# A change to a kernel

A Trainium2 kernel in raw Bass. Each change is traced through the code before it is run; then its result is given, and at the end why.

## The kernel

This version passes the check below. Parts that the changes do not touch are left out, as marked.

~~~python
from contextlib import ExitStack
import concourse.bass as bass
from concourse import mybir
F32 = mybir.dt.float32
F32R = mybir.dt.float32r
BF16 = mybir.dt.bfloat16
I32 = mybir.dt.int32
ALU = mybir.AluOpType
ACT = mybir.ActivationFunctionType
AX = mybir.AxisListType
RED = bass.bass_isa.ReduceOp
P = 128
# ... lines 13 to 15 left out
STRIPS = 4
# ... lines 17 to 19 left out
    N, F = x.shape
    TILES = N // P
    GROUPS = N // ROWS
    FK = F // P
# ... lines 24 to 34 left out
            ident=sb("ident", [P, P]), identb=sb("identb", [P, P], BF16),
# ... lines 36 to 48 left out
def project(nc, dims, x, w, keep, wh_rows, r_row, dsh_row):
    F, TILES, FK, FE = dims["F"], dims["TILES"], dims["FK"], dims["FE"]
    SLOTS = 2
    ident, identb, s_all, d_all = keep["ident"], keep["identb"], keep["s"], keep["d"]
    q_all, f_all, ext, flag, whsum = keep["q"], keep["f"], keep["ext"], keep["flag"], keep["whsum"]
    with ExitStack() as ctx:
# ... lines 55 to 64 left out
        wh = sb("wh", [P, SLOTS, FE])
# ... lines 66 to 69 left out
        bias = sb("bias", [P, 2])
# ... lines 71 to 75 left out
        ps_w = ctx.enter_context(nc.psum_tensor("ps_w", [P, SLOTS, 512], F32))
# ... lines 77 to 106 left out
                def store(i, k):
                    sp.wait_ge(wh_ready, i * SLOTS + k + 1 + SLOTS)
                    sp.dma_start(wh_rows[bass.ds((i * SLOTS + k) * P, P), :], wh[:, k, :]).then_inc(wh_stored[k], 16)
# ... lines 110 to 219 left out
def attend(nc, dims, adj, keep, wh_rows, att_rows, r_row, dsh_row):
    F, TILES, GROUPS, FE, NCH = (dims[k] for k in ("F", "TILES", "GROUPS", "FE", "NCH"))
# ... lines 222 to 226 left out
    identb, ident = keep["identb"], keep["ident"]
    q_all, f_all, flag = keep["q"], keep["f"], keep["flag"]
    with ExitStack() as ctx:
        def sb(name, shape, dt=F32):
            return ctx.enter_context(nc.sbuf_tensor(name, shape, dt))
# ... lines 232 to 244 left out
        acc = ctx.enter_context(nc.psum_tensor("acc", [P, STRIPS, 512], F32))
        turned = ctx.enter_context(nc.psum_tensor("turned", [P, CHUNK, 1024], BF16))
# ... lines 247 to 265 left out
        with nc.Block() as block:
# ... lines 267 to 309 left out
            def _(pe):
                def turn(n, m, k):
                    if k == 0:
                        pe.wait_ge(mask_ready, n + 1)
                    pe.wait_ge(q_made, n * CHUNK + k + 1)
                    for s in range(STRIPS):
                        last = nc.tensor.transpose(turned[:, k, s * P:(s + 1) * P], mask[:, m, s, k * P:(k + 1) * P], identb[:, :])
                    last.then_inc(turn_done, 1)
                def products(n, c, g, k, first=False, final=False):
# ... lines 319 to 330 left out
                    for s in range(STRIPS):
                        cols = slice(s * P, (s + 1) * P)
                        last = nc.tensor.matmul(acc[:, s, 0:FE], q_lo[:, k, cols], g_hi[:, bass.ds(j, 1), :].rearrange("p a f -> p (a f)"),
# ... lines 334 to 385 left out
            def _(act):
# ... lines 387 to 400 left out
                def body(base, g_out=None):
                    for k in range(BODY):
                        high_part(base + k, k)
                        if g_out is not None and k == 3:
                            evacuate(g_out)
# ... lines 406 to 422 left out
def split_parts(nc, dims, keep, wh_rows, g_hi, g_lo, adj_sb):
    TILES, FE = dims["TILES"], dims["FE"]
    f_all = keep["f"]
    SLOTS, PER = 2, 4
    with ExitStack() as ctx:
# ... lines 428 to 438 left out
        with nc.Block() as block:
# ... lines 440 to 448 left out
            def _(act):
                with act.Fori(0, STEPS) as i:
                    for k in range(SLOTS):
                        act.wait_ge(rows_in[k], i * 16 + 16)
                        for t in range(PER):
                            tile = i * (SLOTS * PER) + (k * PER + t)
                            nc.scalar.activation(g_hi[:, bass.ds(tile, 1), :].rearrange("p a f -> p (a f)"), slot(k)[:, t, :], ACT.Copy,
                                                 scale=f_all[:, bass.ds(tile, 1)]).then_inc(hi_made, 1)
# ... lines 457 to 468 left out
def slow_path(nc, dims, adj, keep, wh_rows, att_rows, dsh_row, sem, sb, buf, acc, turned):
    F, TILES, FE = dims["F"], dims["TILES"], dims["FE"]
    W = CHUNK * P
    C = dims["N"] // W
    ident, s_all, ext = keep["ident"], keep["s"], keep["ext"]
# ... lines 474 to 479 left out
    mx = sb("sl_mx", [P, C])
    row = sb("sl_row", [P, 6])
    in1, in2, stored = sem("sl_in1"), sem("sl_in2"), sem("sl_stored")
# ... lines 483 to 486 left out
    turn, wt_done, prod = sem("sl_turn"), sem("sl_wt_done"), sem("sl_prod")
# ... lines 488 to 517 left out
    def tensor(pe):
        with pe.Fori(0, TILES) as t:
            with pe.Fori(0, C) as c:
                n = t * C + c
                pe.wait_ge(pick2, n + 1)
                for k in range(CHUNK):
                    last = nc.tensor.transpose(ps_t[:, k * P:(k + 1) * P], picked[:, k * P:(k + 1) * P], ident[:, :])
                last.then_inc(turn, 1)
                pe.wait_ge(wt_done, n + 1)
                for k in range(CHUNK):
                    last = nc.tensor.matmul(acc[:, 0, 0:FE], wt[:, k * P:(k + 1) * P], whc[:, k, :],
# ... lines 529 to 535 left out
    def vector(dve):
# ... lines 537 to 539 left out
        with dve.Fori(0, TILES) as t:
            with dve.Fori(0, C) as c:
                dve.wait_ge(in1, (t * C + c) * 32 + 32)
                neighbours(dsh, pick1, t * C + c + 1)
                nc.vector.tensor_reduce(mx[:, bass.ds(c, 1)], picked, AX.X, ALU.max).then_inc(max_done, 1)
            def step(i, ins):
                ins.then_inc(row_step, 1)
                dve.wait_ge(row_step, t * 6 + (i + 7))
# ... lines 548 to 555 left out
            dve.wait_ge(stored, t * 16 + 16)
            nc.vector.memset(total, 0.0).then_inc(zeroed, 1)
            with dve.Fori(0, C) as c:
                n = t * C + c
                dve.wait_ge(in2, n * 48 + 48)
                nc.vector.tensor_scalar(z, dsh, row[:, 0:1], row[:, 3:4], ALU.add, ALU.min).then_inc(z_done, 1)
                dve.wait_ge(z_done, n + 1)
                nc.vector.scalar_tensor_tensor(out=lz, in0=z, scalar=SLOPE, in1=z, op0=ALU.mult, op1=ALU.max).then_inc(lz_done, 1)
                dve.wait_ge(ex_done, n + 1)
                neighbours(ex, pick2, n + 1)
                dve.wait_ge(turn, n + 1)
# ... lines 567 to 570 left out
                nc.vector.tensor_tensor(total, total, acc[:, 0, 0:FE], ALU.add).then_inc(add_done, 1)
    return dict(sync=sync, pool=pool, tensor=tensor, scalar=scalar, vector=vector)
def fuse(nc, dims, x, w, keep, wh_rows, att_rows, out):
    F, TILES, GROUPS, FE, FK, N = (dims[k] for k in ("F", "TILES", "GROUPS", "FE", "FK", "N"))
    S = w["abp_w"].shape[0]
    DI = w["fe1_w"].shape[1]
    G1 = w["g1_w"].shape[1]
    ident, whsum = keep["ident"], keep["whsum"]
# ... lines 579 to 588 left out
    with ExitStack() as ctx:
        def sb(name, shape, dt=F32):
            return ctx.enter_context(nc.sbuf_tensor(name, shape, dt))
# ... lines 592 to 595 left out
        vec = {n: sb(n + "_bc", [P, w[n].shape[0]]) for n in spread}
        cpw = sb("cpw_bc", [P, S])
        cpb1 = sb("cpb1", [P, 1])
        d2 = sb("d2", [P, 1])
        half = sb("minus_half", [P, 1])
        prepare(nc, w, mats, bias_of, bias_at, NB, LO_ROW, hi, lo, brow, ones, vec, cpw, cpb1, d2, half)
        def rows(name, width, dt=F32):
            return sb(name, [P, STRIPS, width], dt)
        wh, xr, num = rows("wh_in", FE), rows("x_in", F), rows("att_in", FE)
        wht_hi, wht_lo = rows("wht_hi", F, F32R), rows("wht_lo", F, F32R)
        vt_hi, vt_lo = rows("vt_hi", DI, F32R), rows("vt_lo", DI, F32R)
        abt_hi, abt_lo = rows("abt_hi", S, F32R), rows("abt_lo", S, F32R)
        v, th = rows("v", DI), rows("th", DI)
        ab, e = rows("ab", S), rows("e", S)
        hs0 = rows("hs0", F)
        ha, hs, he, fused = rows("ha", F), rows("hs", F), rows("he", F), rows("fused", F)
        tg = rows("tg", F)
        cj = rows("cj", S)
        st = {n: rows("st_" + n, 6) for n in ("fe", "g", "f", "o")}
        mv = {n: rows("mv_" + n, 2) for n in ("fe", "g", "f", "o")}
        ve = {n: rows("ve_" + n, 3) for n in ("fe", "g", "f", "o")}
        sc = rows("sc", 8)
        ps = ctx.enter_context(nc.psum_tensor("ps", [P, 8, 512], F32))
        steps = ["in_wh", "in_x", "in_att",
# ... lines 620 to 623 left out
                 "t_g", "hi_g", "lo_g", "g2", "tg", "dl", "hh", "m", "f", "f_st", "f_mv", "f_ve", "f_rs", "f_nm", "f_xh", "f_g", "f_n", "y",
                 "o_st", "o_mv", "o_ve", "o_rs", "o_nm", "o_out", "settled", "stored"]
        dma_steps = ("in_wh", "in_x", "in_att", "stored")
        sems = {n: ctx.enter_context(nc.semaphore("fu_" + n)) for n in steps if n not in dma_steps}
        for n in dma_steps:
            for s in range(STRIPS):
                sems[n, s] = ctx.enter_context(nc.semaphore(f"fu_{n}{s}"))
        class Strip:
            def __init__(self, eng, g, s):
                self.eng, self.g, self.s = eng, g, s
            def need(self, *names):
                for n in names:
                    if n in dma_steps:
                        self.eng.wait_ge(sems[n, self.s], self.g * 16 + 32)
                    else:
                        self.eng.wait_ge(sems[n], self.g * STRIPS + (self.s + 1 + STRIPS))
            def free(self, *names):
                for n in names:
                    if n in dma_steps:
                        self.eng.wait_ge(sems[n, self.s], self.g * 16 + 16)
                    else:
                        self.eng.wait_ge(sems[n], self.g * STRIPS + (self.s + 1))
            def settle(self):
                self.eng.sem_inc(sems["settled"], 1)
            def done(self, name, ins):
                if name in dma_steps:
                    ins.then_inc(sems[name, self.s], 16)
                else:
                    ins.then_inc(sems[name], 1)
        with nc.Block() as block:
            @block.sync
            def _(sp):
                for n in steps:
                    if n in dma_steps:
                        for s in range(STRIPS):
                            sp.sem_inc(sems[n, s], 16)
                    else:
                        sp.sem_inc(sems[n], STRIPS)
        xg = x.rearrange("(g s p) f -> g s p f", s=STRIPS, p=P)
        whg = wh_rows.rearrange("(g s p) f -> g s p f", s=STRIPS, p=P)
        attg = att_rows.rearrange("(g s p) f -> g s p f", s=STRIPS, p=P)
        outg = out.rearrange("(g s p) f -> g s p f", s=STRIPS, p=P)
        with nc.Block() as block:
            @block.sync
            def _(sp):
                with sp.Fori(0, GROUPS) as g:
                    for s in range(STRIPS):
                        k = Strip(sp, g, s)
                        k.free("hs0", "t_wh")
                        k.done("in_wh", sp.dma_start(wh[:, s, :], whg[bass.ds(g, 1), s].rearrange("g p f -> (g p) f")))
                    for s in range(STRIPS):
                        k = Strip(sp, g, s)
                        k.free("hn", "wr")
                        k.done("in_att", sp.dma_start(num[:, s, :], attg[bass.ds(g, 1), s].rearrange("g p f -> (g p) f")))
                    for s in range(STRIPS):
# ... lines 679 to 698 stand in the diff
                        nc.tensor.matmul(o, a_hi, hi[mat][:, i, c0:c1], start=False, stop=False)
# ... lines 700 to 819 stand in the diff
            def _(pool):
                def inverse_std(k, n):
                    k.need(n + "_mv")
                    k.settle()
                    k.done(n + "_ve", nc.gpsimd.tensor_scalar(ve[n][:, k.s, 0:1], mv[n][:, k.s, 1:2], EPS, None, ALU.add))
                    k.need(n + "_ve")
                    k.done(n + "_rs", nc.gpsimd.tensor_tensor(ve[n][:, k.s, 1:2], ve[n][:, k.s, 0:1], half[:, :], ALU.pow))
                    k.need(n + "_rs")
# ... lines 828 to 954 stand in the diff
    with ExitStack() as ctx:
        def sb(name, shape, dt=F32):
            return ctx.enter_context(nc.sbuf_tensor(name, shape, dt))
        def sem(name):
            return ctx.enter_context(nc.semaphore(name))
        raw = sb("raw", [P, SLOTS, WIDE])
        braw = sb("braw", [LO_ROW + 1, NB])
        bhi = sb("bhi", [LO_ROW + 1, NB], F32R)
        small = sb("small", [P, 2])
        araw = sb("araw", [LO_ROW + 1, cpw.shape[1]])
        raw_in = [sem(f"wp_raw_in{k}") for k in range(SLOTS)]
        vec_in = sem("wp_vec_in")
        bias_in = sem("wp_bias_in")
        cleared = sem("wp_cleared")
        hi_made = sem("wp_hi_made")
        lo_made = sem("wp_lo_made")
        bias_hi = sem("wp_bias_hi")
        summed = sem("wp_summed")
        done = sem("wp_done")
        S = cpw.shape[1]
        DT = bias_at["W_bcdt"] + 2 * S
        n_vec = len(vec) + 3
        n_bias = 2 * len(mats) + 2
        with nc.Block() as block:
            @block.sync
            def _(sp):
                for i, (n, (m, k, c)) in enumerate(mats.items()):
                    if i >= SLOTS:
                        sp.wait_ge(lo_made, i - SLOTS + 1)
                    sp.dma_start(raw[:, i % SLOTS, 0:k * c].rearrange("p (k c) -> p k c", k=k),
                                 m.rearrange("(k p) c -> p k c", p=P)).then_inc(raw_in[i % SLOTS], 16)
            @block.scalar
            def _(act):
# ... lines 988 to 994 left out
                for n, t in vec.items():
                    act.dma_start(t[:, :], w[n].partition_broadcast(P)).then_inc(vec_in, 16)
                act.dma_start(cpw[:, :], w["cp_w"].rearrange("s o -> (s o)").partition_broadcast(P)).then_inc(vec_in, 16)
                act.dma_start(small[:, 0:1], w["cp_b"].partition_broadcast(P)).then_inc(vec_in, 16)
                act.dma_start(small[:, 1:2], w["D"].partition_broadcast(P)).then_inc(vec_in, 16)
                for i, (n, (m, k, c)) in enumerate(mats.items()):
                    act.wait_ge(raw_in[i % SLOTS], 16 * (i // SLOTS + 1))
                    nc.scalar.copy(hi[n][:, :, :].rearrange("p k c -> p (k c)"), raw[:, i % SLOTS, 0:k * c]).then_inc(hi_made, 1)
                act.wait_ge(summed, 2)
                act.wait_ge(cleared, 1)
                nc.scalar.copy(brow[0:1, :], braw[0:1, :]).then_inc(bias_hi, 1)
                nc.scalar.copy(bhi[LO_ROW:LO_ROW + 1, :], braw[LO_ROW:LO_ROW + 1, :]).then_inc(bias_hi, 1)
# ... lines 1007 to 1011 left out
            def _(dve):
                nc.vector.memset(ones[:, :].bitcast(F32), 1.0).then_inc(done, 1)
                for i, (n, (m, k, c)) in enumerate(mats.items()):
                    dve.wait_ge(hi_made, i + 1)
                    nc.vector.tensor_tensor(lo[n][:, :, :].rearrange("p k c -> p (k c)"), raw[:, i % SLOTS, 0:k * c],
                                            hi[n][:, :, :].rearrange("p k c -> p (k c)").bitcast(F32), ALU.subtract).then_inc(lo_made, 1)
                dve.wait_ge(bias_in, 16 * n_bias)
                for r in (0, LO_ROW):
                    nc.vector.tensor_tensor(braw[r:r + 1, DT:DT + S], braw[r:r + 1, DT:DT + S], araw[r:r + 1, :], ALU.add).then_inc(summed, 1)
                dve.wait_ge(vec_in, 16 * n_vec)
                nc.vector.tensor_scalar(cpb1[:, :], small[:, 0:1], 1.0, None, ALU.add).then_inc(done, 1)
                nc.vector.tensor_scalar(d2[:, :], small[:, 1:2], 2.0, None, ALU.mult).then_inc(done, 1)
                dve.wait_ge(bias_hi, 2)
                nc.vector.tensor_tensor(brow[LO_ROW:LO_ROW + 1, :], braw[LO_ROW:LO_ROW + 1, :], bhi[LO_ROW:LO_ROW + 1, :].bitcast(F32),
                                        ALU.subtract).then_inc(done, 1)
# ... lines 1027 to 1044 left out
~~~

## The check

Each version is built for the chip and then run in the instruction-level simulator with its race detector on. The run must end, and the outputs must be finite and agree with the reference within bounds. A version can fail by a data race, a semaphore race, a deadlock, NaN or inf, wrong values, a read of memory that it has not written, or a refusal by the build. The simulator fills memory that was never written with NaN and refuses most reads of bytes that still belong to an earlier tile. The race detector takes semaphore waits and drains, with what follows from them, as order. Queue order serves between TensorE's matmuls and transposes, except in the row-tile case below; on another engine it does not order a compute instruction's write after an earlier compute instruction's read, whatever the distance. It also counts as data races, when nothing orders them, two engines on one PSUM bank and 32-partition quadrant, reads included; two matmuls from different row tiles of one tiling mode into one bank and quadrant; and two Pool instructions in which different Q7 cores both read or both write the same 16 partitions, the cores being counted from each operand's start partition. A wait on an engine's compute instruction covers its earlier compute instructions. Most reads of SBUF or PSUM bytes last written under another tensor's name are refused, padding included.

## Change 1, to the kernel above

~~~diff
--- before.py
+++ after.py
@@ -679,20 +679,22 @@
                         k = Strip(sp, g, s)
                         k.free("y")
                         k.done("in_x", sp.dma_start(xr[:, s, :], xg[bass.ds(g, 1), s].rearrange("g p f -> (g p) f")))
+            half_of = dict(t_wh=0, fe1=1, bc=0, t_fe=1, fe2=0, t_ab=1, abp=0, t_hs0=1, hz_h=0, hz_z=1, t_u=0, out=1,
+                           t_co=0, g1=1, t_g=0, g2=1)
+            def bank(name, k):
+                return ps[:, half_of[name] * STRIPS + k.s, :]
+            def blocks(t, k, n):
+                return [t[:, k.s, i * P:(i + 1) * P] for i in range(n)]
             @block.tensor
             def _(pe):
-                place = {n: i for i, n in enumerate(
-                    ("t_wh", "fe1", "bc", "t_ab", "abp", "t_fe", "fe2", "t_hs0", "hz_h", "hz_z", "t_u", "out", "t_co", "g1", "t_g", "g2"))}
-                def bank(name, s):
-                    return ps[:, place[name] % 2 * STRIPS + s, :]
-                def turn(k, name, blocks):
-                    for i, b in enumerate(blocks):
-                        last = nc.tensor.transpose(bank(name, k.s)[:, i * P:(i + 1) * P], b, ident[:, :])
+                def turn(k, name, parts):
+                    for i, b in enumerate(parts):
+                        last = nc.tensor.transpose(bank(name, k)[:, i * P:(i + 1) * P], b, ident[:, :])
                     k.done(name, last)
                 def product(k, name, mat, left_hi, left_lo, c0=0, c1=None):
                     _, nk, nc_ = mats[mat]
                     c1 = nc_ if c1 is None else c1
-                    o = bank(name, k.s)[:, 0:c1 - c0]
+                    o = bank(name, k)[:, 0:c1 - c0]
                     nc.tensor.matmul(o, ones[:, :], brow[:, bias_at[mat] + c0:bias_at[mat] + c1], start=True, stop=False)
                     for i in range(nk):
                         a_hi, a_lo = left_hi[:, k.s, i * P:(i + 1) * P], left_lo[:, k.s, i * P:(i + 1) * P]
@@ -700,120 +702,143 @@
                         nc.tensor.matmul(o, a_hi, lo[mat][:, i, c0:c1], start=False, stop=False)
                         last = nc.tensor.matmul(o, a_lo, hi[mat][:, i, c0:c1], start=False, stop=i == nk - 1)
                     k.done(name, last)
+                def t_wh(k):
+                    k.need("in_wh")
+                    k.free("lo_g")
+                    turn(k, "t_wh", blocks(wh, k, FK))
+                def fe1(k):
+                    k.need("lo_wh")
+                    k.free("tg")
+                    product(k, "fe1", "fe1_w", wht_hi, wht_lo)
+                def bc(k):
+                    product(k, "bc", "W_bcdt", wht_hi, wht_lo)
+                def t_fe(k):
+                    k.need("fe_v")
+                    turn(k, "t_fe", blocks(v, k, DI // P))
+                def fe2(k):
+                    k.need("lo_fe", "ab")
+                    product(k, "fe2", "fe2_w", vt_hi, vt_lo)
+                def t_ab(k):
+                    turn(k, "t_ab", [ab[:, k.s, :]])
+                def abp(k):
+                    k.need("lo_ab", "he")
+                    product(k, "abp", "abp_w", abt_hi, abt_lo)
+                def t_hs0(k):
+                    k.need("hs0")
+                    turn(k, "t_hs0", blocks(hs0, k, FK))
+                def hz(k):
+                    k.need("lo_hs0")
+                    product(k, "hz_h", "W_hz", wht_hi, wht_lo, 0, DI)
+                    product(k, "hz_z", "W_hz", wht_hi, wht_lo, DI, 2 * DI)
+                def t_u(k):
+                    k.need("u")
+                    turn(k, "t_u", blocks(v, k, DI // P))
+                def out_(k):
+                    k.need("lo_u")
+                    product(k, "out", "out_w", vt_hi, vt_lo)
+                def t_co(k):
+                    k.need("hs", "ha")
+                    turn(k, "t_co", blocks(ha, k, FK) + blocks(hs, k, FK))
+                def g1(k):
+                    k.need("lo_co")
+                    product(k, "g1", "g1_w", vt_hi, vt_lo)
+                def t_g(k):
+                    k.need("g_v")
+                    turn(k, "t_g", blocks(v, k, G1 // P))
+                def g2(k):
+                    k.need("lo_g")
+                    product(k, "g2", "g2_w", vt_hi, vt_lo)
                 with pe.Fori(0, GROUPS) as g:
-                    strips = [Strip(pe, g, s) for s in range(STRIPS)]
-                    for k in strips:
-                        k.need("in_wh")
-                        k.free("lo_g")
-                        turn(k, "t_wh", [wh[:, k.s, i * P:(i + 1) * P] for i in range(FK)])
-                    for k in strips:
-                        k.need("lo_wh")
-                        k.free("tg")
-                        product(k, "fe1", "fe1_w", wht_hi, wht_lo)
-                    for k in strips:
-                        product(k, "bc", "W_bcdt", wht_hi, wht_lo)
-                    for k in strips:
-                        k.need("ab", "fe_xh")
-                        turn(k, "t_ab", [ab[:, k.s, :]])
-                    for k in strips:
-                        k.need("lo_ab")
-                        product(k, "abp", "abp_w", abt_hi, abt_lo)
-                    for k in strips:
-                        k.need("fe_v")
-                        turn(k, "t_fe", [v[:, k.s, i * P:(i + 1) * P] for i in range(DI // P)])
-                    for k in strips:
-                        k.need("lo_fe", "hs0")
-                        product(k, "fe2", "fe2_w", vt_hi, vt_lo)
-                    for k in strips:
-                        turn(k, "t_hs0", [hs0[:, k.s, i * P:(i + 1) * P] for i in range(FK)])
-                    for k in strips:
-                        k.need("lo_hs0", "he")
-                        product(k, "hz_h", "W_hz", wht_hi, wht_lo, 0, DI)
-                    for k in strips:
-                        product(k, "hz_z", "W_hz", wht_hi, wht_lo, DI, 2 * DI)
-                    for k in strips:
-                        k.need("u")
-                        turn(k, "t_u", [v[:, k.s, i * P:(i + 1) * P] for i in range(DI // P)])
-                    for k in strips:
-                        k.need("lo_u")
-                        product(k, "out", "out_w", vt_hi, vt_lo)
-                    for k in strips:
-                        k.need("hs", "ha")
-                        turn(k, "t_co", [t[:, k.s, i * P:(i + 1) * P] for t in (ha, hs) for i in range(FK)])
-                    for k in strips:
-                        k.need("lo_co")
-                        product(k, "g1", "g1_w", vt_hi, vt_lo)
-                    for k in strips:
-                        k.need("g_v")
-                        turn(k, "t_g", [v[:, k.s, i * P:(i + 1) * P] for i in range(G1 // P)])
-                    for k in strips:
-                        k.need("lo_g")
-                        product(k, "g2", "g2_w", vt_hi, vt_lo)
-            def bank_of(i, s):
-                return ps[:, i % 2 * STRIPS + s, :]
+                    a, b, c, d = (Strip(pe, g, s) for s in range(STRIPS))
+                    t_wh(a), t_wh(b), fe1(a), t_wh(c), fe1(b), t_wh(d), fe1(c), fe1(d)
+                    bc(a), bc(b), bc(c), t_fe(a), bc(d), t_fe(b)
+                    fe2(a), t_ab(a), t_fe(c), fe2(b), t_ab(b), t_fe(d), abp(a), fe2(c), t_ab(c), abp(b)
+                    t_hs0(a), fe2(d), t_ab(d), abp(c), t_hs0(b)
+                    hz(a), abp(d), t_hs0(c), hz(b), t_hs0(d), hz(c), t_u(a), hz(d), t_u(b)
+                    out_(a), t_u(c), out_(b), t_u(d), out_(c), t_co(a), out_(d), t_co(b)
+                    g1(a), t_co(c), g1(b), t_co(d), g1(c), t_g(a), g1(d)
+                    g2(a), t_g(b), g2(b), t_g(c), g2(c), t_g(d), g2(d)
             @block.scalar
             def _(act):
-                def high(k, name, src_step, dst, src, width, scale=1.0):
-                    k.need(src_step)
-                    k.done(name, nc.scalar.activation(dst[:, k.s, 0:width], src[:, 0:width], ACT.Copy, scale=scale))
-                with act.Fori(0, GROUPS) as g:
-                    strips = [Strip(act, g, s) for s in range(STRIPS)]
-                    for k in strips:
-                        k.free("hz_z")
-                        high(k, "hi_wh", "t_wh", wht_hi, bank_of(0, k.s), F)
-                    for k in strips:
-                        k.need("fe_nm")
-                        k.done("fe_xh", nc.scalar.activation(v[:, k.s, :], bank_of(1, k.s), ACT.Identity,
-                                                             scale=ve["fe"][:, k.s, 1:2], bias=ve["fe"][:, k.s, 2:3]))
-                    for k in strips:
-                        k.need("mx")
-                        k.done("e", nc.scalar.activation(e[:, k.s, :], bank_of(2, k.s)[:, 2 * S:3 * S], ACT.Exp,
-                                                         bias=sc[:, k.s, 0:1], accum_out=sc[:, k.s, 1:2]))
-                    for k in strips:
-                        high(k, "hi_ab", "t_ab", abt_hi, bank_of(3, k.s), S)
-                    for k in strips:
-                        k.need("fe_n")
-                        k.done("fe_th", nc.scalar.activation(th[:, k.s, :], v[:, k.s, :], ACT.Tanh, scale=0.5))
-                    for k in strips:
-                        high(k, "hi_fe", "t_fe", vt_hi, bank_of(5, k.s), DI, 0.5)
-                    for k in strips:
-                        high(k, "hi_hs0", "t_hs0", wht_hi, bank_of(7, k.s), F)
-                    for k in strips:
-                        k.need("fe2")
-                        k.done("he", nc.scalar.copy(he[:, k.s, :], bank_of(6, k.s)[:, 0:F]))
-                    for k in strips:
-                        k.need("hz_z", "fe_v")
-                        k.done("z_th", nc.scalar.activation(th[:, k.s, :], bank_of(9, k.s), ACT.Tanh, scale=0.5))
-                    for k in strips:
-                        k.need("fe2")
-                        high(k, "hi_u", "t_u", vt_hi, bank_of(10, k.s), DI, 0.5)
-                    for k in strips:
-                        k.need("out", "c1")
-                        k.done("hs", nc.scalar.activation(hs[:, k.s, :], bank_of(11, k.s)[:, 0:F], ACT.Copy, scale=sc[:, k.s, 4:5]))
-                    for k in strips:
-                        high(k, "hi_co", "t_co", vt_hi, bank_of(12, k.s), G1)
-                    for k in strips:
-                        k.need("g_nm")
-                        k.done("g_xh", nc.scalar.activation(v[:, k.s, :], bank_of(13, k.s), ACT.Identity,
-                                                            scale=ve["g"][:, k.s, 1:2], bias=ve["g"][:, k.s, 2:3]))
-                    for k in strips:
-                        k.need("g_n")
-                        k.done("g_th", nc.scalar.activation(th[:, k.s, :], v[:, k.s, :], ACT.Tanh, scale=0.5))
-                    for k in strips:
-                        high(k, "hi_g", "t_g", vt_hi, bank_of(14, k.s), G1, 0.5)
-                    for k in strips:
-                        k.need("g2")
-                        k.done("tg", nc.scalar.activation(tg[:, k.s, :], bank_of(15, k.s)[:, 0:F], ACT.Tanh, scale=0.5))
-                    for k in strips:
-                        k.need("f_nm")
-                        k.done("f_xh", nc.scalar.activation(fused[:, k.s, :], fused[:, k.s, :], ACT.Identity,
-                                                            scale=ve["f"][:, k.s, 1:2], bias=ve["f"][:, k.s, 2:3]))
-                    for k in strips:
-                        k.need("o_nm")
-                        k.done("o_out", nc.scalar.activation(fused[:, k.s, :], fused[:, k.s, :], ACT.Identity,
-                                                             scale=ve["o"][:, k.s, 1:2], bias=ve["o"][:, k.s, 2:3]))
-                        k.need("o_out")
-                        k.done("stored", act.dma_start(outg[bass.ds(g, 1), k.s].rearrange("g p f -> (g p) f"), fused[:, k.s, :]))
+                def high(k, name, dst, width, scale=1.0):
+                    k.need("t_" + name)
+                    k.done("hi_" + name, nc.scalar.activation(dst[:, k.s, 0:width], bank("t_" + name, k)[:, 0:width], ACT.Copy, scale=scale))
+                def normal(k, n, dst, src):
+                    k.need(n + "_nm")
+                    k.done({"fe": "fe_xh", "g": "g_xh", "f": "f_xh", "o": "o_out"}[n],
+                           nc.scalar.activation(dst, src, ACT.Identity, scale=ve[n][:, k.s, 1:2], bias=ve[n][:, k.s, 2:3]))
+                def hi_wh(k):
+                    k.free("hz_z")
+                    high(k, "wh", wht_hi, F)
+                def fe_xh(k):
+                    k.free("t_g")
+                    normal(k, "fe", v[:, k.s, :], bank("fe1", k))
+                def e_(k):
+                    k.need("mx")
+                    k.done("e", nc.scalar.activation(e[:, k.s, :], bank("bc", k)[:, 2 * S:3 * S], ACT.Exp,
+                                                     bias=sc[:, k.s, 0:1], accum_out=sc[:, k.s, 1:2]))
+                def fe_th(k):
+                    k.need("fe_n")
+                    k.done("fe_th", nc.scalar.activation(th[:, k.s, :], v[:, k.s, :], ACT.Tanh, scale=0.5))
+                def hi_fe(k):
+                    k.free("g2")
+                    high(k, "fe", vt_hi, DI, 0.5)
+                def hi_ab(k):
+                    high(k, "ab", abt_hi, S)
+                def he_(k):
+                    k.need("fe2")
+                    k.free("f")
+                    k.done("he", nc.scalar.copy(he[:, k.s, :], bank("fe2", k)[:, 0:F]))
+                def hi_hs0(k):
+                    high(k, "hs0", wht_hi, F)
+                def z_th(k):
+                    k.need("hz_z", "fe_v")
+                    k.done("z_th", nc.scalar.activation(th[:, k.s, :], bank("hz_z", k), ACT.Tanh, scale=0.5))
+                def hi_u(k):
+                    high(k, "u", vt_hi, DI, 0.5)
+                def hs_(k):
+                    k.need("out", "c1")
+                    k.done("hs", nc.scalar.activation(hs[:, k.s, :], bank("out", k)[:, 0:F], ACT.Copy, scale=sc[:, k.s, 4:5]))
+                def hi_co(k):
+                    high(k, "co", vt_hi, G1)
+                def g_xh(k):
+                    normal(k, "g", v[:, k.s, :], bank("g1", k))
+                def g_th(k):
+                    k.need("g_n")
+                    k.done("g_th", nc.scalar.activation(th[:, k.s, :], v[:, k.s, :], ACT.Tanh, scale=0.5))
+                def hi_g(k):
+                    high(k, "g", vt_hi, G1, 0.5)
+                def tg_(k):
+                    k.need("g2")
+                    k.free("m")
+                    k.done("tg", nc.scalar.activation(tg[:, k.s, :], bank("g2", k)[:, 0:F], ACT.Tanh, scale=0.5))
+                def f_xh(k):
+                    normal(k, "f", fused[:, k.s, :], fused[:, k.s, :])
+                def store(k):
+                    normal(k, "o", fused[:, k.s, :], fused[:, k.s, :])
+                    k.need("o_out")
+                    k.done("stored", act.dma_start(outg[bass.ds(k.g, 1), k.s].rearrange("g p f -> (g p) f"), fused[:, k.s, :]))
+                def body(g, tail):
+                    a, b, c, d = (Strip(act, g, s) for s in range(STRIPS))
+                    prev = [Strip(act, g - 1, s) for s in range(STRIPS)]
+                    def last(step, i):
+                        if tail:
+                            step(prev[i])
+                    hi_wh(a), hi_wh(b), hi_wh(c), hi_wh(d)
+                    fe_xh(a), fe_xh(b), fe_xh(c), fe_th(a), fe_xh(d)
+                    e_(a), fe_th(b), e_(b), last(f_xh, 0), fe_th(c), e_(c), hi_fe(a), fe_th(d), e_(d), last(f_xh, 1)
+                    hi_fe(b), he_(a), hi_ab(a), hi_fe(c), he_(b), hi_ab(b), hi_fe(d), he_(c), hi_ab(c), hi_hs0(a)
+                    he_(d), hi_ab(d), hi_hs0(b), z_th(a), hi_hs0(c), last(f_xh, 2), z_th(b), hi_hs0(d), last(f_xh, 3), z_th(c), hi_u(a), z_th(d), hi_u(b)
+                    hs_(a), hi_u(c), last(store, 0), hs_(b), hi_u(d), last(store, 1), hs_(c), hi_co(a), last(store, 2), hs_(d), hi_co(b), last(store, 3)
+                    hi_co(c), g_xh(a), hi_co(d), g_th(a), g_xh(b), g_th(b), g_xh(c), hi_g(a), g_th(c), g_xh(d)
+                    hi_g(b), tg_(a), g_th(d), hi_g(c), tg_(b), hi_g(d), tg_(c), tg_(d)
+                body(0, False)
+                with act.Fori(1, GROUPS) as g:
+                    body(g, True)
+                for s in range(STRIPS):
+                    f_xh(Strip(act, GROUPS - 1, s))
+                for s in range(STRIPS):
+                    store(Strip(act, GROUPS - 1, s))
                 for s in range(STRIPS):
                     act.wait_ge(sems["stored", s], 16 * (GROUPS + 1))
             @block.gpsimd
@@ -828,127 +853,181 @@
                     k.settle()
                     k.done(n + "_nm", nc.gpsimd.tensor_scalar(ve[n][:, k.s, 2:3], mv[n][:, k.s, 0:1], ve[n][:, k.s, 1:2], -1.0,
                                                               ALU.mult, ALU.mult))
-                with pool.Fori(0, GROUPS) as g:
-                    strips = [Strip(pool, g, s) for s in range(STRIPS)]
-                    for k in strips:
-                        inverse_std(k, "fe")
-                    for k in strips:
-                        inverse_std(k, "g")
-                    for k in strips:
-                        k.need("hs", "ha", "he")
-                        k.done("dl", nc.gpsimd.tensor_tensor(ha[:, k.s, :], ha[:, k.s, :], hs[:, k.s, :], ALU.subtract))
-                        k.done("hh", nc.gpsimd.tensor_tensor(he[:, k.s, :], he[:, k.s, :], hs[:, k.s, :], ALU.add))
-                    for k in strips:
+                def fe_n(k):
+                    k.need("fe_g")
+                    k.done("fe_n", nc.gpsimd.tensor_tensor(v[:, k.s, :], v[:, k.s, :], vec["fe_ln_b"][:, :], ALU.add))
+                def f_n(k):
+                    k.need("f_g")
+                    k.done("f_n", nc.gpsimd.tensor_tensor(fused[:, k.s, :], fused[:, k.s, :], vec["ln_b"][:, :], ALU.add))
+                def y(k):
+                    k.need("f_n", "in_x")
+                    k.done("y", nc.gpsimd.tensor_tensor(fused[:, k.s, :], fused[:, k.s, :], xr[:, k.s, :], ALU.add))
+                def differences(k):
+                    k.need("hs", "ha", "he", "t_co")
+                    k.done("dl", nc.gpsimd.tensor_tensor(ha[:, k.s, :], ha[:, k.s, :], hs[:, k.s, :], ALU.subtract))
+                    k.done("hh", nc.gpsimd.tensor_tensor(he[:, k.s, :], he[:, k.s, :], hs[:, k.s, :], ALU.add))
+                def body(g, tail):
+                    a, b, c, d = (Strip(pool, g, s) for s in range(STRIPS))
+                    prev = [Strip(pool, g - 1, s) for s in range(STRIPS)] if tail else []
+                    inverse_std(a, "fe"), inverse_std(b, "fe"), fe_n(a), inverse_std(c, "fe"), fe_n(b), inverse_std(d, "fe"), fe_n(c), fe_n(d)
+                    for k in prev:
                         inverse_std(k, "f")
-                    for k in strips:
+                    for k in prev:
+                        f_n(k), y(k)
+                    for k in prev:
                         inverse_std(k, "o")
+                    differences(a), differences(b)
+                    inverse_std(a, "g"), differences(c), inverse_std(b, "g"), differences(d), inverse_std(c, "g"), inverse_std(d, "g")
+                body(0, False)
+                with pool.Fori(1, GROUPS) as g:
+                    body(g, True)
+                prev = [Strip(pool, GROUPS - 1, s) for s in range(STRIPS)]
+                for k in prev:
+                    inverse_std(k, "f")
+                for k in prev:
+                    f_n(k), y(k)
+                for k in prev:
+                    inverse_std(k, "o")
             @block.vector
             def _(dve):
-                def low(k, name, hi_step, dst, src, hi_t, width, scale=1.0):
-                    k.need(hi_step)
-                    k.done(name, nc.vector.scalar_tensor_tensor(out=dst[:, k.s, 0:width], in0=src[:, 0:width], scalar=scale,
-                                                                in1=hi_t[:, k.s, 0:width].bitcast(F32), op0=ALU.mult, op1=ALU.subtract))
-                def moments(strips, n, src):
-                    for k in strips:
-                        k.need({"fe": "fe1", "g": "g1", "f": "f", "o": "y"}[n])
-                        k.done(n + "_st", nc.vector.bn_stats(st[n][:, k.s, :], src(k)))
-                    for k in strips:
-                        k.need(n + "_st")
-                        k.settle()
-                        k.done(n + "_mv", nc.vector.bn_aggr(mv[n][:, k.s, :], st[n][:, k.s, :]))
-                def scale_shift(strips, n, t, gain, shift):
-                    for k in strips:
-                        k.need(n + "_xh")
-                        k.done(n + "_g", nc.vector.tensor_tensor(t[:, k.s, :], t[:, k.s, :], vec[gain][:, :], ALU.mult))
-                    for k in strips:
-                        k.need(n + "_g")
-                        k.done(n + "_n", nc.vector.tensor_tensor(t[:, k.s, :], t[:, k.s, :], vec[shift][:, :], ALU.add))
-                def twice_silu(strips, n):
-                    for k in strips:
-                        k.need(n + "_th")
-                        k.done(n + "_v", nc.vector.scalar_tensor_tensor(out=v[:, k.s, :], in0=th[:, k.s, :], scalar=1.0, in1=v[:, k.s, :],
-                                                                        op0=ALU.add, op1=ALU.mult))
-                with dve.Fori(0, GROUPS) as g:
-                    strips = [Strip(dve, g, s) for s in range(STRIPS)]
-                    for k in strips:
-                        low(k, "lo_wh", "hi_wh", wht_lo, bank_of(0, k.s), wht_hi, F)
-                    moments(strips, "fe", lambda k: bank_of(1, k.s))
-                    for k in strips:
-                        k.need("bc")
-                        k.done("mx", nc.vector.tensor_reduce(sc[:, k.s, 0:1], bank_of(2, k.s)[:, 2 * S:3 * S], AX.X, ALU.max, negate=True))
-                    scale_shift(strips, "fe", v, "fe_ln_g", "fe_ln_b")
-                    for k in strips:
-                        k.need("e")
-                        k.done("es", nc.vector.reciprocal(sc[:, k.s, 2:3], sc[:, k.s, 1:2]))
-                    for k in strips:
-                        k.free("cd")
-                        k.done("cd", nc.vector.scalar_tensor_tensor(out=cj[:, k.s, :], in0=bank_of(2, k.s)[:, S:2 * S], scalar=1.0, in1=cpw[:, :],
-                                                                    op0=ALU.mult, op1=ALU.mult, accum_out=sc[:, k.s, 3:4]))
-                    for k in strips:
-                        k.need("es")
-                        k.done("ab", nc.vector.scalar_tensor_tensor(out=ab[:, k.s, :], in0=e[:, k.s, :], scalar=sc[:, k.s, 2:3],
-                                                                    in1=bank_of(2, k.s)[:, 0:S], op0=ALU.mult, op1=ALU.mult))
-                    for k in strips:
-                        k.need("cd")
-                        k.done("c1", nc.vector.tensor_tensor(sc[:, k.s, 4:5], sc[:, k.s, 3:4], cpb1[:, :], ALU.add))
-                    for k in strips:
-                        low(k, "lo_ab", "hi_ab", abt_lo, bank_of(3, k.s), abt_hi, S)
-                    twice_silu(strips, "fe")
-                    for k in strips:
-                        k.need("abp")
-                        k.done("hs0", nc.vector.tensor_tensor(hs0[:, k.s, :], bank_of(4, k.s)[:, 0:F], wh[:, k.s, 0:F], ALU.mult))
-                    for k in strips:
-                        low(k, "lo_fe", "hi_fe", vt_lo, bank_of(5, k.s), vt_hi, DI, 0.5)
-                    for k in strips:
-                        low(k, "lo_hs0", "hi_hs0", wht_lo, bank_of(7, k.s), wht_hi, F)
-                    for k in strips:
+                def low(k, name, dst, hi_t, width, scale=1.0):
+                    k.need("hi_" + name)
+                    k.done("lo_" + name, nc.vector.scalar_tensor_tensor(
+                        out=dst[:, k.s, 0:width], in0=bank("t_" + name, k)[:, 0:width], scalar=scale,
+                        in1=hi_t[:, k.s, 0:width].bitcast(F32), op0=ALU.mult, op1=ALU.subtract))
+                def moments(k, n, made, src):
+                    k.need(made)
+                    k.done(n + "_st", nc.vector.bn_stats(st[n][:, k.s, :], src))
+                def mean_var(k, n):
+                    k.need(n + "_st")
+                    k.settle()
+                    k.done(n + "_mv", nc.vector.bn_aggr(mv[n][:, k.s, :], st[n][:, k.s, :]))
+                def gain(k, n, t, by):
+                    k.need(n + "_xh")
+                    k.done(n + "_g", nc.vector.tensor_tensor(t[:, k.s, :], t[:, k.s, :], vec[by][:, :], ALU.mult))
+                def twice_silu(k, n):
+                    k.need(n + "_th")
+                    k.done(n + "_v", nc.vector.scalar_tensor_tensor(out=v[:, k.s, :], in0=th[:, k.s, :], scalar=1.0, in1=v[:, k.s, :],
+                                                                    op0=ALU.add, op1=ALU.mult))
+                def lo_wh(k):
+                    low(k, "wh", wht_lo, wht_hi, F)
+                def fe_st(k):
+                    moments(k, "fe", "fe1", bank("fe1", k))
+                def fe_mv(k):
+                    mean_var(k, "fe")
+                def fe_g(k):
+                    gain(k, "fe", v, "fe_ln_g")
+                def mx(k):
+                    k.need("bc")
+                    k.done("mx", nc.vector.tensor_reduce(sc[:, k.s, 0:1], bank("bc", k)[:, 2 * S:3 * S], AX.X, ALU.max, negate=True))
+                def c_dot(k):
+                    k.need("e")
+                    k.free("cd")
+                    k.done("cd", nc.vector.scalar_tensor_tensor(out=cj[:, k.s, :], in0=bank("bc", k)[:, S:2 * S], scalar=1.0, in1=cpw[:, :],
+                                                                op0=ALU.mult, op1=ALU.mult, accum_out=sc[:, k.s, 3:4]))
+                def ab_(k):
+                    k.done("es", nc.vector.reciprocal(sc[:, k.s, 2:3], sc[:, k.s, 1:2]))
+                    k.need("es")
+                    k.done("ab", nc.vector.scalar_tensor_tensor(out=ab[:, k.s, :], in0=e[:, k.s, :], scalar=sc[:, k.s, 2:3],
+                                                                in1=bank("bc", k)[:, 0:S], op0=ALU.mult, op1=ALU.mult))
+                def c1(k):
+                    k.need("cd")
+                    k.done("c1", nc.vector.tensor_tensor(sc[:, k.s, 4:5], sc[:, k.s, 3:4], cpb1[:, :], ALU.add))
+                def fe_v(k):
+                    twice_silu(k, "fe")
+                def lo_fe(k):
+                    low(k, "fe", vt_lo, vt_hi, DI, 0.5)
+                def lo_ab(k):
+                    low(k, "ab", abt_lo, abt_hi, S)
+                def hs0_(k):
+                    k.need("abp")
+                    k.done("hs0", nc.vector.tensor_tensor(hs0[:, k.s, :], bank("abp", k)[:, 0:F], wh[:, k.s, 0:F], ALU.mult))
+                def lo_hs0(k):
+                    low(k, "hs0", wht_lo, wht_hi, F)
+                def attention(ks):
+                    for k in ks:
                         k.need("in_att")
                         k.done("nn", nc.vector.tensor_scalar(sc[:, k.s, 5:6], num[:, k.s, F:F + 1], 0.0, None, ALU.is_equal))
-                    for k in strips:
+                    for k in ks:
                         k.need("nn")
                         k.done("ws", nc.vector.scalar_tensor_tensor(out=sc[:, k.s, 6:7], in0=sc[:, k.s, 5:6], scalar=float(N),
                                                                     in1=num[:, k.s, F:F + 1], op0=ALU.mult, op1=ALU.add))
-                    for k in strips:
+                    for k in ks:
                         k.need("ws")
                         k.done("wr", nc.vector.reciprocal(sc[:, k.s, 7:8], sc[:, k.s, 6:7]))
-                    for k in strips:
+                    for k in ks:
                         k.done("hn", nc.vector.scalar_tensor_tensor(out=ha[:, k.s, :], in0=whsum[:, :], scalar=sc[:, k.s, 5:6],
                                                                     in1=num[:, k.s, 0:F], op0=ALU.mult, op1=ALU.add))
-                    for k in strips:
+                    for k in ks:
                         k.need("wr", "hn")
                         k.done("ha", nc.vector.tensor_scalar(ha[:, k.s, :], ha[:, k.s, :], sc[:, k.s, 7:8], None, ALU.mult))
-                    for k in strips:
-                        k.need("z_th")
-                        k.done("w", nc.vector.scalar_tensor_tensor(out=v[:, k.s, :], in0=th[:, k.s, :], scalar=1.0, in1=bank_of(9, k.s),
-                                                                   op0=ALU.add, op1=ALU.mult))
-                    for k in strips:
-                        k.need("w")
-                        k.done("u", nc.vector.scalar_tensor_tensor(out=v[:, k.s, :], in0=v[:, k.s, :], scalar=d2[:, :], in1=bank_of(8, k.s),
-                                                                   op0=ALU.add, op1=ALU.mult))
-                    for k in strips:
-                        low(k, "lo_u", "hi_u", vt_lo, bank_of(10, k.s), vt_hi, DI, 0.5)
-                    for k in strips:
-                        low(k, "lo_co", "hi_co", vt_lo, bank_of(12, k.s), vt_hi, G1)
-                    moments(strips, "g", lambda k: bank_of(13, k.s))
-                    scale_shift(strips, "g", v, "g_ln_g", "g_ln_b")
-                    twice_silu(strips, "g")
-                    for k in strips:
-                        low(k, "lo_g", "hi_g", vt_lo, bank_of(14, k.s), vt_hi, G1, 0.5)
-                    for k in strips:
-                        k.need("tg", "dl")
-                        k.done("m", nc.vector.scalar_tensor_tensor(out=tg[:, k.s, :], in0=tg[:, k.s, :], scalar=1.0, in1=ha[:, k.s, :],
-                                                                   op0=ALU.add, op1=ALU.mult))
-                    for k in strips:
-                        k.need("m", "hh")
-                        k.free("stored")
-                        k.done("f", nc.vector.scalar_tensor_tensor(out=fused[:, k.s, :], in0=tg[:, k.s, :], scalar=0.5, in1=he[:, k.s, :],
-                                                                   op0=ALU.mult, op1=ALU.add))
-                    moments(strips, "f", lambda k: fused[:, k.s, :])
-                    scale_shift(strips, "f", fused, "ln_g", "ln_b")
-                    for k in strips:
-                        k.need("f_n", "in_x")
-                        k.done("y", nc.vector.tensor_tensor(fused[:, k.s, :], fused[:, k.s, :], xr[:, k.s, :], ALU.add))
-                    moments(strips, "o", lambda k: fused[:, k.s, :])
+                def u_(k):
+                    k.need("z_th")
+                    k.done("w", nc.vector.scalar_tensor_tensor(out=v[:, k.s, :], in0=th[:, k.s, :], scalar=1.0, in1=bank("hz_z", k),
+                                                               op0=ALU.add, op1=ALU.mult))
+                    k.need("w")
+                    k.done("u", nc.vector.scalar_tensor_tensor(out=v[:, k.s, :], in0=v[:, k.s, :], scalar=d2[:, :], in1=bank("hz_h", k),
+                                                               op0=ALU.add, op1=ALU.mult))
+                def lo_u(k):
+                    low(k, "u", vt_lo, vt_hi, DI, 0.5)
+                def lo_co(k):
+                    low(k, "co", vt_lo, vt_hi, G1)
+                def g_st(k):
+                    moments(k, "g", "g1", bank("g1", k))
+                def g_mv(k):
+                    mean_var(k, "g")
+                def g_gn(k):
+                    gain(k, "g", v, "g_ln_g")
+                    k.need("g_g")
+                    k.done("g_n", nc.vector.tensor_tensor(v[:, k.s, :], v[:, k.s, :], vec["g_ln_b"][:, :], ALU.add))
+                def g_v(k):
+                    twice_silu(k, "g")
+                def lo_g(k):
+                    low(k, "g", vt_lo, vt_hi, G1, 0.5)
+                def m(k):
+                    k.need("tg", "dl")
+                    k.done("m", nc.vector.scalar_tensor_tensor(out=tg[:, k.s, :], in0=tg[:, k.s, :], scalar=1.0, in1=ha[:, k.s, :],
+                                                               op0=ALU.add, op1=ALU.mult))
+                def f(k):
+                    k.need("m", "hh")
+                    k.free("stored")
+                    k.done("f", nc.vector.scalar_tensor_tensor(out=fused[:, k.s, :], in0=tg[:, k.s, :], scalar=0.5, in1=he[:, k.s, :],
+                                                               op0=ALU.mult, op1=ALU.add))
+                def f_st(k):
+                    moments(k, "f", "f", fused[:, k.s, :])
+                def f_mv(k):
+                    mean_var(k, "f")
+                def f_g(k):
+                    gain(k, "f", fused, "ln_g")
+                def o_st(k):
+                    moments(k, "o", "y", fused[:, k.s, :])
+                def o_mv(k):
+                    mean_var(k, "o")
+                def body(g, tail):
+                    a, b, c, d = (Strip(dve, g, s) for s in range(STRIPS))
+                    prev = [Strip(dve, g - 1, s) for s in range(STRIPS)]
+                    def last(step, *of):
+                        for i in of if tail else ():
+                            step(prev[i])
+                    lo_wh(a), lo_wh(b), last(m, 0), lo_wh(c), last(m, 1), lo_wh(d)
+                    fe_st(a), fe_mv(a), last(m, 2), fe_st(b), fe_mv(b), fe_g(a), fe_st(c), fe_mv(c), fe_g(b), last(m, 3)
+                    fe_st(d), fe_mv(d), fe_g(c), mx(a), last(f, 0), fe_g(d), mx(b), last(f, 1), last(f_st, 0), c_dot(a), ab_(a)
+                    mx(c), fe_v(a), last(f, 2), last(f_st, 1), last(f_mv, 0, 1), c_dot(b), ab_(b), fe_v(b), last(f, 3), mx(d), lo_fe(a)
+                    c_dot(c), ab_(c), fe_v(c), lo_fe(b), lo_ab(a), c_dot(d), ab_(d), fe_v(d), lo_fe(c), lo_ab(b), hs0_(a), last(f_st, 2, 3), last(f_mv, 2, 3), lo_fe(d)
+                    lo_ab(c), hs0_(b), lo_hs0(a), lo_ab(d), hs0_(c), lo_hs0(b), hs0_(d), lo_hs0(c), lo_hs0(d)
+                    c1(a), c1(b), c1(c), c1(d)
+                    last(f_g, 0, 1), u_(a), last(f_g, 2, 3), u_(b), lo_u(a), attention([a, b]), u_(c), lo_u(b), u_(d)
+                    lo_u(c), attention([c, d]), lo_u(d), last(o_st, 0), last(o_mv, 0), lo_co(a), last(o_st, 1), last(o_mv, 1), lo_co(b), lo_co(c)
+                    last(o_st, 2), last(o_mv, 2), g_st(a), g_mv(a), lo_co(d), last(o_st, 3), last(o_mv, 3)
+                    g_gn(a), g_st(b), g_mv(b), g_v(a), g_gn(b), g_st(c), g_mv(c), g_v(b), lo_g(a), g_gn(c), g_st(d), g_mv(d), g_v(c), lo_g(b), g_gn(d)
+                    g_v(d), lo_g(c), lo_g(d)
+                body(0, False)
+                with dve.Fori(1, GROUPS) as g:
+                    body(g, True)
+                prev = [Strip(dve, GROUPS - 1, s) for s in range(STRIPS)]
+                for step in (m, f, f_st, f_mv, f_g, o_st, o_mv):
+                    for k in prev:
+                        step(k)
 def prepare(nc, w, mats, bias_of, bias_at, NB, LO_ROW, hi, lo, brow, ones, vec, cpw, cpb1, d2, half):
     WIDE = max(k * c for _, k, c in mats.values())
     SLOTS = 2
~~~

### Trace

1. Hunks in order.
 - PSUM map: `half_of` replaces `place`; each strip has bank s (half 0) and bank 4+s (half 1) of `ps`. `t_fe`/`fe2` now come before `t_ab`/`abp`.
 - TensorE: the per-step loops over four strips become one skewed list per group. The needs change: `fe2` needs `lo_fe`, `ab`; `abp` needs `lo_ab`, `he`.
 - ScalarE: skewed list with `body(0, False)`, `Fori(1, GROUPS)` and a closing tail; `f_xh` and `store` of group g-1 run inside group g.
 - GpSimd: takes over `fe_n`, `f_n`, `y`; `differences` also needs `t_co`; `f` and `o` normalisation is delayed by one group.
 - VectorE: skewed list; `m`, `f`, `f_st`, `f_mv`, `f_g`, `o_st`, `o_mv` are delayed by one group; `attention` runs on two strips at a time.

2. Semaphore arithmetic. Each compute semaphore starts at STRIPS = 4. Group g, strip s brings it to 4g+s+5, which is `need`; `free` waits for 4g+s+1, the previous group's value. This requires every step to be issued a, b, c, d by one engine. The lists keep that order, e.g. `last(f_mv, 0, 1)` then `last(f_mv, 2, 3)`, and `attention([a, b])` then `([c, d])`. `fe_n`, `f_n` and `y` each have one incrementing engine after the block that preloads them. Counting is sound.

3. PSUM half 0, per strip: t_wh, bc, fe2, abp, hz_h, t_u, t_co, t_g. Does each writer wait for all readers of the previous tenant?
 - bc follows fe1 on TensorE, which waited for `lo_wh`.
 - fe2 waits for `ab`, issued after `c_dot`, which needed `e`, which needed `mx`.
 - abp waits for `he`; hz waits for `lo_hs0`, later than the `hs0` read.
 - t_u needs `u`; t_co follows out, which needed `lo_u`; t_g follows g1, which needed `lo_co`; t_wh frees `lo_g`.
 Closed.

4. Half 1: fe1, t_fe, t_ab, t_hs0, hz_z, out, g1, g2. t_fe needs `fe_v`, downstream of `fe_xh`; t_ab follows fe2, which needed `lo_fe`; t_hs0 follows abp, which needed `lo_ab`; out follows `lo_u`; g1 follows t_co, which needed `hs`; fe1 frees `tg`. Two readers of one bank are ordered too: `low` needs `hi_`, `w` needs `z_th`, and `fe_xh` comes through `fe_nm` after `fe_st`. The Trainium skill's PSUM page counts two engines reading one bank and quadrant as a collision, and these waits separate them.

5. SBUF reuse across the delayed tail. Can `hn` overwrite `ha` while `m` of g-1 reads it? `f` needs `m` on VectorE before `attention` starts: closed. Can `tg_` overwrite `tg` under `f` of g-1? `tg_` frees only `m`, but `he_` earlier on ScalarE does `k.free("f")`: closed. Can `hs_` overwrite `hs` under `hh` of g-1? `hs_` needs `c1`, issued after all four `f`, which needed `hh`: closed. `fused` is rewritten only after `k.free("stored")`. `dl` overwrites `ha` after `t_co`.

6. New GpSimd operands `v`, `fused`, `xr` and the `vec` rows are SBUF float tiles, so no PSUM operand reaches that engine. `in_x` frees `y` of g-1, which runs within group g and needs only `in_x` of g-1; `in_wh` and `in_att` of group g are queued ahead, so the load queue makes no cycle.

7. Can the skewed lists block one another? Group 0 first, without tail. VectorE passes `fe_g(a)` once ScalarE has run `fe_xh(a)`; GpSimd's `inverse_std(c)` comes after `fe_n(a)`, which needs only `fe_g(a)`. `mx(d)` needs bc(d), placed after t_fe(a), which needs `fe_v(a)`, already issued. `hs0_(d)` needs abp(d), after hz(a), which needs `lo_hs0(a)`, also issued earlier. `lo_u(b)` needs `hi_u(b)`, which follows `z_th(d)`; that needs hz(d), after t_u(a): available. `lo_u(d)` needs `hi_u(d)`, which follows `hs_(b)` and out(b): available with no tail. The g chain (g_xh, g_n, g_th, g_v, lo_g) is skewed alike on its engines. Group 0 runs through.

8. Group 1, the first with `tail` true, front part. `f_xh` of strip 0 stands before `fe_th(c)` and needs `f_mv` 0. That is issued before `c_dot(b)`, whose `e(b)` stands ahead of `f_xh` 0 on ScalarE: fine. `f_xh` 2 stands before `hi_hs0(d)` and needs `f_mv` 2, issued before `lo_fe(d)`: fine. `last(f_g, 2, 3)` needs `f_xh` 3, which follows `hi_hs0(d)` and precedes `z_th(c)`: fine. `f` needs `stored` of group -1: the preload of 16 meets it.

9. Group 1, the stores. ScalarE: `hs_(a), hi_u(c), last(store, 0), hs_(b), hi_u(d), last(store, 1)`. VectorE: `lo_u(c), attention([c, d]), lo_u(d), last(o_st, 0), last(o_mv, 0), lo_co(a)`. Is `o_mv` of strip 0 available when `store` 0 is reached?
 - `store` calls `normal(k, "o", ...)`, whose `k.need("o_nm")` waits for (1-1)*4 + 0+1+4 = 5. The preload is 4 and group 0's body increments no `o_nm`.
 - `o_nm` 5 comes from `inverse_std(k, "o")` on GpSimd, which starts with `k.need("o_mv")`, again 5.
 - `o_mv` 5 is the VectorE instruction placed after `lo_u(d)`.
 - `lo_u(d)` does `k.need("hi_u")` for strip 3 of group 1: 4+3+5 = 12. After group 0 it is 8, and `hi_u` a, b, c bring 11.
 - The twelfth increment is `hi_u(d)`, behind `store` 0 on ScalarE.
 The cycle is store 0, o_nm, o_mv, lo_u(d), hi_u(d), store 0.

10. Can anything overtake? The Trainium skill's TensorE page states that ScalarE and VectorE queues are strict FIFO, and the waits sit in each engine's own stream. `hi_u(d)` cannot pass `store` 0, nor can `o_st` 0 pass `lo_u(d)`. No other instruction increments `o_mv`, `o_nm` or `hi_u`. The circle holds on every schedule.

11. The one condition is a second group: `Fori(1, GROUPS)` must make at least one trip. The value of N is not printed. A body that carries the previous group's tail only makes sense with more than one group.

12. Weighing. No race or bank conflict was found in steps 3 to 6, and group 0 completes. In group 1 ScalarE stops at `store` of strip 0, VectorE at `lo_u(d)`, GpSimd at `inverse_std` for `o`, and TensorE soon after at out(d), which needs `lo_u(d)`. The forecast is a deadlock, certain once GROUPS is at least 2.

Verdict before the run: it deadlocks (chance of passing: 4 in 100).

### Result

The version deadlocked.

~~~text
DeadlockException: Deadlock detected!
simulate(): machine quiescent with 34 timeline(s) still parked — deadlock:
  core 0 I-3227: parked on SemWait { wait: SyncWait { sync_type: semaphore, id: 207, ant_name: Some("fu_lo_u"), wait_mode: sem_ge_reg, wait_value: None, wait_reg: Some("PE_tmp_2939") }, receive_overhead_ns: 29 }
  core 0 I-3695: parked on SemWait { wait: SyncWait { sync_type: semaphore, id: 253, ant_name: Some("fu_o_nm"), wait_mode: sem_ge_reg, wait_value: None, wait_reg: Some("Activation_tmp_3609") }, receive_overhead_ns: 8 }
  core 0 I-4033: parked on SemWait { wait: SyncWait { sync_type: semaphore, id: 250, ant_name: Some("fu_o_mv"), wait_mode: sem_ge_reg, wait_value: None, wait_reg: Some("Pool_tmp_3968") }, receive_overhead_ns: 8 }
  core 0 I-4726: parked on SemWait { wait: SyncWait { sync_
~~~

## Trying a fix

Step 9 found this: PE waits on `fu_lo_u`, Activation on `fu_o_nm`, Pool on `fu_o_mv`; the fourth wait (I-4726) is cut off. Stores 1 to 3 slip alike behind `lo_co` a, c, d. Each `o_mv` must precede the `low` its store blocks; all move on VectorE.

~~~diff
--- before.py
+++ after.py
@@ -1018,6 +1018,6 @@
                     c1(a), c1(b), c1(c), c1(d)
                     last(f_g, 0, 1), u_(a), last(f_g, 2, 3), u_(b), lo_u(a), attention([a, b]), u_(c), lo_u(b), u_(d)
-                    lo_u(c), attention([c, d]), lo_u(d), last(o_st, 0), last(o_mv, 0), lo_co(a), last(o_st, 1), last(o_mv, 1), lo_co(b), lo_co(c)
-                    last(o_st, 2), last(o_mv, 2), g_st(a), g_mv(a), lo_co(d), last(o_st, 3), last(o_mv, 3)
+                    lo_u(c), attention([c, d]), last(o_st, 0), last(o_mv, 0), lo_u(d), last(o_st, 1), last(o_mv, 1), lo_co(a), last(o_st, 2), last(o_mv, 2), lo_co(b)
+                    last(o_st, 3), last(o_mv, 3), lo_co(c), g_st(a), g_mv(a), lo_co(d)
                     g_gn(a), g_st(b), g_mv(b), g_v(a), g_gn(b), g_st(c), g_mv(c), g_v(b), lo_g(a), g_gn(c), g_st(d), g_mv(d), g_v(c), lo_g(b), g_gn(d)
                     g_v(d), lo_g(c), lo_g(d)
~~~

Each `o_mv` now precedes the `low` step whose `hi_` follows its store: `lo_u(d)`, then `lo_co` a, b and c. It needs only `y`, whose `f_g` stands earlier. `o_mv` 3 also comes before `lo_co(d)`, so `g_xh(a)` ahead of `hi_co(d)` no longer closes a circle through GpSimd. Counts and strip order stay. The remaining risk is a race in the skewed tail that the deadlock hid; a recount of the waits found none. Chance of passing: 85 in 100.

The patched version passed the check.

The pass confirms that the group 1 circles are open and that no race lay behind them; the patched version was not run on a chip. The patch cures the order, not the waits. "Each `o_mv` must precede" holds for the ScalarE list as it stands. The stores could instead move later there, in strip order, but the circle through `g_xh(a)` would need a move of its own. The four moves were not tested apart.

## Why change 1 failed

The rule, from the code with the skill's strict-FIFO statement: an in-order engine cannot pass a wait whose source needs its own later instruction. Before the change, one group's `f` and `o` steps ended every list they stood in, with the store last on ScalarE, so no step of that group was queued behind them. A chip would hang too (not run).

The trace in hindsight. Step 9 decided it: its needs of 5 and 12 recount correctly. The stops that step 12 names at `store`, at `inverse_std` for `o` and at out(d) fit the three printed waits. The result settles step 11: `GROUPS` is at least 2. The walk ended at the first circle, so the later ones, through `lo_co` and through `g_xh(a)`, went unnamed. Steps 3 to 6 found no race; the patched version leaves those waits unchanged, and it passed.

To carry over. When a software-pipelined tail is woven into in-order engine lists, follow each tail wait through the other engines, and check that no link needs an instruction listed later on the waiting engine. Repeat this for every strip, and also for main-line steps queued behind the tail on a helper engine.
